# Delta-rule chunk on the Pool engine: first step's key product issued ahead of the feature normalisation, with the key scale applied to vbar

A Trainium2 kernel in raw Bass, reviewed for correctness before it was run.

## The reference

~~~python
import numpy as np
import jax
import jax.numpy as jnp
def _softmax(x, axis=-1):
    return jax.nn.softmax(x, axis=axis)
def _gelu(x):
    return jax.nn.gelu(x, approximate=True)
def _silu(x):
    return jax.nn.silu(x)
def _sigmoid(x):
    return jax.nn.sigmoid(x)
def _layernorm(x, axis=-1, eps=1e-05):
    m = jnp.mean(x, axis=axis, keepdims=True)
    v = jnp.var(x, axis=axis, keepdims=True)
    return (x - m) / jnp.sqrt(v + eps)
def _scatter_add(tgt, idx, src, axis=0):
    return tgt.at[idx].add(src)
def _segment_sum(src, seg, n):
    return jax.ops.segment_sum(src, seg, n)
kernel_name = 'mk_adaln_d2_jaxref_r8_344745'
def setup_inputs(seed: int=0):
    np.random.seed(seed)
    _w = jnp.asarray
    def _L0_attn_setup():
        import jax, jax.numpy as jnp
        import numpy as np
        D_MODEL = 128
        NUM_HEADS = 16
        DEPTH = D_MODEL // NUM_HEADS
        B, T = (2, 256)
        def _rope(x):
            H = x.shape[1]
            D = x.shape[-1]
            inv_freq = 1.0 / 10000.0 ** (jnp.arange(0, D, 2, dtype=jnp.float32) / D)
            freqs = jnp.arange(H, dtype=jnp.float32)[:, None] * inv_freq[None, :]
            sin = jnp.sin(freqs)[:, None, :]
            cos = jnp.cos(freqs)[:, None, :]
            x1 = x[..., ::2]
            x2 = x[..., 1::2]
            rot = jnp.stack([x1 * cos - x2 * sin, x1 * sin + x2 * cos], axis=-1)
            return rot.reshape(x.shape)
        key = jax.random.key(seed)
        k_x, k_wq, k_bq, k_wf, k_bf = jax.random.split(key, 5)
        lim_qkv = 1.0 / np.sqrt(D_MODEL)
        lim_fc = 1.0 / np.sqrt(D_MODEL)
        return {'x': jax.random.normal(k_x, (B, T, D_MODEL), dtype=jnp.float32), 'w_qkv': jax.random.uniform(k_wq, (D_MODEL, 3 * D_MODEL), jnp.float32, -lim_qkv, lim_qkv), 'b_qkv': jax.random.uniform(k_bq, (3 * D_MODEL,), jnp.float32, -lim_qkv, lim_qkv), 'w_fc': jax.random.uniform(k_wf, (D_MODEL, D_MODEL), jnp.float32, -lim_fc, lim_fc), 'b_fc': jax.random.uniform(k_bf, (D_MODEL,), jnp.float32, -lim_fc, lim_fc)}
    _L0_attn_in = _L0_attn_setup()
    def _L0_ffn_setup():
        import jax, jax.numpy as jnp
        import numpy as np
        H = 128
        I = 88
        E = 64
        TOP_K = 8
        NG = 8
        TOPK_GROUP = 4
        N_SHARED = 2
        ROUTED_SCALE = 2.5
        S_I = I * N_SHARED
        def _route(x, gate_w, gate_bias):
            T = x.shape[0]
            logits = x @ gate_w.T
            scores = jax.nn.sigmoid(logits)
            scores_for_choice = scores + gate_bias[None, :]
            grp = scores_for_choice.reshape(T, NG, E // NG)
            group_scores = jnp.sum(jax.lax.top_k(grp, 2)[0], axis=-1)
            _, gidx = jax.lax.top_k(group_scores, TOPK_GROUP)
            gmask = jnp.zeros((T, NG), dtype=scores.dtype).at[jnp.arange(T)[:, None], gidx].set(1.0)
            emask = jnp.repeat(gmask, E // NG, axis=1)
            masked = jnp.where(emask > 0, scores_for_choice, 0.0)
            _, topk_idx = jax.lax.top_k(masked, TOP_K)
            topk_w = jnp.take_along_axis(scores, topk_idx, axis=1)
            topk_w = topk_w / (jnp.sum(topk_w, axis=-1, keepdims=True) + 1e-20)
            topk_w = topk_w * ROUTED_SCALE
            rw = jnp.zeros((T, E), dtype=scores.dtype).at[jnp.arange(T)[:, None], topk_idx].add(topk_w)
            return rw
        def _mlp(x, gw, uw, dw):
            return jax.nn.silu(x @ gw.T) * (x @ uw.T) @ dw.T
        key = jax.random.key(seed)
        ks = jax.random.split(key, 10)
        sc = 0.02
        return {'hidden_states': jax.random.normal(ks[0], (1, 128, H), dtype=jnp.float32), 'gate_w': sc * jax.random.normal(ks[1], (E, H), dtype=jnp.float32), 'gate_bias': sc * jax.random.normal(ks[2], (E,), dtype=jnp.float32), 'Wg': sc * jax.random.normal(ks[3], (E, I, H), dtype=jnp.float32), 'Wu': sc * jax.random.normal(ks[4], (E, I, H), dtype=jnp.float32), 'Wd': sc * jax.random.normal(ks[5], (E, H, I), dtype=jnp.float32), 'Sg': sc * jax.random.normal(ks[6], (S_I, H), dtype=jnp.float32), 'Su': sc * jax.random.normal(ks[7], (S_I, H), dtype=jnp.float32), 'Sd': sc * jax.random.normal(ks[8], (H, S_I), dtype=jnp.float32)}
    _L0_ffn_in = _L0_ffn_setup()
    _L0_c = _w((lambda *s: np.random.randn(*s).astype(np.float32) * 0.05)(16, 128))
    _L0_wmod = _w((lambda *s: np.random.randn(*s).astype(np.float32) * 0.05)(128, 6 * 128) * 128 ** (-0.5))
    def _L1_attn_setup():
        import jax, jax.numpy as jnp
        import numpy as np
        HEADS = 16
        NU = 1
        EPS = 1e-06
        def dpfp(k):
            x = jax.nn.relu(jnp.concatenate([k, -k], axis=-1))
            x_rolled = jnp.concatenate([jnp.roll(x, i, axis=-1) for i in range(1, NU + 1)], axis=-1)
            x_repeat = jnp.concatenate([x] * NU, axis=-1)
            phi = x_repeat * x_rolled
            return phi / (jnp.sum(phi, axis=-1, keepdims=True) + EPS)
        key = jax.random.key(seed)
        ks = jax.random.split(key, 7)
        S, B, D, H = (512, 4, 128, HEADS)
        scale = 0.02
        return {'x': jax.random.normal(ks[0], (S, B, D), dtype=jnp.float32), 'Wq': jax.random.normal(ks[1], (D, D), dtype=jnp.float32) * scale, 'Wk': jax.random.normal(ks[2], (D, D), dtype=jnp.float32) * scale, 'Wv': jax.random.normal(ks[3], (D, D), dtype=jnp.float32) * scale, 'Wb': jax.random.normal(ks[4], (D, H), dtype=jnp.float32) * scale, 'Wo': jax.random.normal(ks[5], (D, D), dtype=jnp.float32) * scale, 'bo': jnp.zeros((D,), dtype=jnp.float32)}
    _L1_attn_in = _L1_attn_setup()
    def _L1_ffn_setup():
        import jax, jax.numpy as jnp
        import numpy as np
        TOP_K = 2
        key = jax.random.key(seed)
        ks = jax.random.split(key, 5)
        B, T, D, F, E = (2, 256, 128, 512, 8)
        x = jax.random.normal(ks[0], (B, T, D), dtype=jnp.float32)
        router_w = jax.random.normal(ks[1], (D, E + 1), dtype=jnp.float32) * 0.02
        router_b = jax.random.normal(ks[2], (E + 1,), dtype=jnp.float32) * 0.02
        w1 = jax.random.normal(ks[3], (E, D, F), dtype=jnp.float32) * 0.02
        w2 = jax.random.normal(ks[4], (E, F, D), dtype=jnp.float32) * 0.02
        return {'x': x, 'router_w': router_w, 'router_b': router_b, 'w1': w1, 'w2': w2}
    _L1_ffn_in = _L1_ffn_setup()
    _L1_c = _w((lambda *s: np.random.randn(*s).astype(np.float32) * 0.05)(16, 128))
    _L1_wmod = _w((lambda *s: np.random.randn(*s).astype(np.float32) * 0.05)(128, 6 * 128) * 128 ** (-0.5))
    _d = {'L0_attn_x': _L0_attn_in['x'], 'L0_attn_w_qkv': _L0_attn_in['w_qkv'], 'L0_attn_b_qkv': _L0_attn_in['b_qkv'], 'L0_attn_w_fc': _L0_attn_in['w_fc'], 'L0_attn_b_fc': _L0_attn_in['b_fc'], 'L0_ffn_gate_w': _L0_ffn_in['gate_w'], 'L0_ffn_gate_bias': _L0_ffn_in['gate_bias'], 'L0_ffn_Wg': _L0_ffn_in['Wg'], 'L0_ffn_Wu': _L0_ffn_in['Wu'], 'L0_ffn_Wd': _L0_ffn_in['Wd'], 'L0_ffn_Sg': _L0_ffn_in['Sg'], 'L0_ffn_Su': _L0_ffn_in['Su'], 'L0_ffn_Sd': _L0_ffn_in['Sd'], 'L0_c': _L0_c, 'L0_wmod': _L0_wmod, 'L1_attn_Wq': _L1_attn_in['Wq'], 'L1_attn_Wk': _L1_attn_in['Wk'], 'L1_attn_Wv': _L1_attn_in['Wv'], 'L1_attn_Wb': _L1_attn_in['Wb'], 'L1_attn_Wo': _L1_attn_in['Wo'], 'L1_attn_bo': _L1_attn_in['bo'], 'L1_ffn_router_w': _L1_ffn_in['router_w'], 'L1_ffn_router_b': _L1_ffn_in['router_b'], 'L1_ffn_w1': _L1_ffn_in['w1'], 'L1_ffn_w2': _L1_ffn_in['w2'], 'L1_c': _L1_c, 'L1_wmod': _L1_wmod}
    _x0 = _d['L0_attn_x']
    _d['L0_attn_x'] = jax.random.normal(jax.random.fold_in(jax.random.key(seed), 1), (16, 256, 128), dtype=_x0.dtype)
    del _x0
    return _d
def reference(L0_attn_x, L0_attn_w_qkv, L0_attn_b_qkv, L0_attn_w_fc, L0_attn_b_fc, L0_ffn_gate_w, L0_ffn_gate_bias, L0_ffn_Wg, L0_ffn_Wu, L0_ffn_Wd, L0_ffn_Sg, L0_ffn_Su, L0_ffn_Sd, L0_c, L0_wmod, L1_attn_Wq, L1_attn_Wk, L1_attn_Wv, L1_attn_Wb, L1_attn_Wo, L1_attn_bo, L1_ffn_router_w, L1_ffn_router_b, L1_ffn_w1, L1_ffn_w2, L1_c, L1_wmod):
    def _L0_attn_ref(x, w_qkv, b_qkv, w_fc, b_fc):
        import jax, jax.numpy as jnp
        import numpy as np
        D_MODEL = 128
        NUM_HEADS = 16
        DEPTH = D_MODEL // NUM_HEADS
        B, T = (2, 256)
        def _rope(x):
            H = x.shape[1]
            D = x.shape[-1]
            inv_freq = 1.0 / 10000.0 ** (jnp.arange(0, D, 2, dtype=jnp.float32) / D)
            freqs = jnp.arange(H, dtype=jnp.float32)[:, None] * inv_freq[None, :]
            sin = jnp.sin(freqs)[:, None, :]
            cos = jnp.cos(freqs)[:, None, :]
            x1 = x[..., ::2]
            x2 = x[..., 1::2]
            rot = jnp.stack([x1 * cos - x2 * sin, x1 * sin + x2 * cos], axis=-1)
            return rot.reshape(x.shape)
        Bs, Ts, C = x.shape
        H, D = (NUM_HEADS, DEPTH)
        qkv = x @ w_qkv + b_qkv
        qkv = qkv.reshape(Bs, Ts, 3, H, D)
        qkv = jnp.transpose(qkv, (2, 0, 3, 1, 4))
        q, k, v = (qkv[0], qkv[1], qkv[2])
        q = _rope(q)
        k = _rope(k)
        scores = jnp.einsum('bhtd,bhsd->bhts', q, k) / jnp.sqrt(jnp.float32(D))
        attn = jax.nn.softmax(scores, axis=-1)
        out = jnp.einsum('bhts,bhsd->bhtd', attn, v)
        out = jnp.transpose(out, (0, 2, 1, 3)).reshape(Bs, Ts, C)
        return out @ w_fc + b_fc
    def _L0_ffn_ref(hidden_states, gate_w, gate_bias, Wg, Wu, Wd, Sg, Su, Sd):
        import jax, jax.numpy as jnp
        import numpy as np
        H = 128
        I = 88
        E = 64
        TOP_K = 8
        NG = 8
        TOPK_GROUP = 4
        N_SHARED = 2
        ROUTED_SCALE = 2.5
        S_I = I * N_SHARED
        def _route(x, gate_w, gate_bias):
            T = x.shape[0]
            logits = x @ gate_w.T
            scores = jax.nn.sigmoid(logits)
            scores_for_choice = scores + gate_bias[None, :]
            grp = scores_for_choice.reshape(T, NG, E // NG)
            group_scores = jnp.sum(jax.lax.top_k(grp, 2)[0], axis=-1)
            _, gidx = jax.lax.top_k(group_scores, TOPK_GROUP)
            gmask = jnp.zeros((T, NG), dtype=scores.dtype).at[jnp.arange(T)[:, None], gidx].set(1.0)
            emask = jnp.repeat(gmask, E // NG, axis=1)
            masked = jnp.where(emask > 0, scores_for_choice, 0.0)
            _, topk_idx = jax.lax.top_k(masked, TOP_K)
            topk_w = jnp.take_along_axis(scores, topk_idx, axis=1)
            topk_w = topk_w / (jnp.sum(topk_w, axis=-1, keepdims=True) + 1e-20)
            topk_w = topk_w * ROUTED_SCALE
            rw = jnp.zeros((T, E), dtype=scores.dtype).at[jnp.arange(T)[:, None], topk_idx].add(topk_w)
            return rw
        def _mlp(x, gw, uw, dw):
            return jax.nn.silu(x @ gw.T) * (x @ uw.T) @ dw.T
        B, S, _ = hidden_states.shape
        x = hidden_states.reshape(B * S, H)
        rw = _route(x, gate_w, gate_bias)
        expert_out = jax.vmap(lambda gw_, uw_, dw_: _mlp(x, gw_, uw_, dw_))(Wg, Wu, Wd)
        routed = jnp.einsum('eth,te->th', expert_out, rw)
        shared = _mlp(x, Sg, Su, Sd)
        out = (routed + shared).reshape(B, S, H)
        return out
    def _L1_attn_ref(x, Wq, Wk, Wv, Wb, Wo, bo):
        import jax, jax.numpy as jnp
        import numpy as np
        HEADS = 16
        NU = 1
        EPS = 1e-06
        def dpfp(k):
            x = jax.nn.relu(jnp.concatenate([k, -k], axis=-1))
            x_rolled = jnp.concatenate([jnp.roll(x, i, axis=-1) for i in range(1, NU + 1)], axis=-1)
            x_repeat = jnp.concatenate([x] * NU, axis=-1)
            phi = x_repeat * x_rolled
            return phi / (jnp.sum(phi, axis=-1, keepdims=True) + EPS)
        S, B, D = x.shape
        H = HEADS
        dk = D // H
        d_dot = 2 * dk * NU
        q = dpfp((x @ Wq).reshape(S, B, H, dk))
        k = dpfp((x @ Wk).reshape(S, B, H, dk))
        v = (x @ Wv).reshape(S, B, H, dk)
        beta = jax.nn.sigmoid(x @ Wb).reshape(S, B, H, 1)
        W0 = jnp.zeros((B, H, dk, d_dot), dtype=x.dtype)
        def step(W, inputs):
            k_i, v_i, q_i, b_i = inputs
            v_bar = jnp.einsum('bhvk,bhk->bhv', W, k_i)
            W = W + jnp.einsum('bhv,bhk->bhvk', b_i * (v_i - v_bar), k_i)
            y = jnp.einsum('bhvk,bhk->bhv', W, q_i)
            return (W, y.reshape(B, H * dk))
        _, outputs = jax.lax.scan(step, W0, (k, v, q, beta))
        return outputs @ Wo + bo
    def _L1_ffn_ref(x, router_w, router_b, w1, w2):
        import jax, jax.numpy as jnp
        import numpy as np
        TOP_K = 2
        E = w1.shape[0]
        logits = x @ router_w + router_b
        probs = jax.nn.softmax(logits, axis=-1)
        top_v, top_i = jax.lax.top_k(probs, TOP_K)
        gates = jnp.sum(jax.nn.one_hot(top_i, E + 1, dtype=x.dtype) * top_v[..., None], axis=-2)
        h = jax.nn.gelu(jnp.einsum('btd,edf->ebtf', x, w1), approximate=False)
        y = jnp.einsum('ebtf,efd->ebtd', h, w2)
        out = jnp.einsum('bte,ebtd->btd', gates[..., :E], y) + gates[..., E:] * x
        return out
    x = L0_attn_x
    mod = (_silu(L0_c) @ L0_wmod).reshape(L0_c.shape[0], 6, 1, -1)
    sa, ca, ga, sb, cb, gb = (mod[:, 0], mod[:, 1], mod[:, 2], mod[:, 3], mod[:, 4], mod[:, 5])
    ga = (2 * (ga >= 0) - 1) * jnp.maximum(jnp.abs(ga), 0.25)
    gb = (2 * (gb >= 0) - 1) * jnp.maximum(jnp.abs(gb), 0.25)
    h = _layernorm(x, axis=-1) * (1 + ca) + sa
    x = x + ga * _L0_attn_ref(h, L0_attn_w_qkv, L0_attn_b_qkv, L0_attn_w_fc, L0_attn_b_fc)
    h = _layernorm(x, axis=-1) * (1 + cb) + sb
    x = x + gb * _L0_ffn_ref(h, L0_ffn_gate_w, L0_ffn_gate_bias, L0_ffn_Wg, L0_ffn_Wu, L0_ffn_Wd, L0_ffn_Sg, L0_ffn_Su, L0_ffn_Sd)
    mod = (_silu(L1_c) @ L1_wmod).reshape(L1_c.shape[0], 6, 1, -1)
    sa, ca, ga, sb, cb, gb = (mod[:, 0], mod[:, 1], mod[:, 2], mod[:, 3], mod[:, 4], mod[:, 5])
    ga = (2 * (ga >= 0) - 1) * jnp.maximum(jnp.abs(ga), 0.25)
    gb = (2 * (gb >= 0) - 1) * jnp.maximum(jnp.abs(gb), 0.25)
    h = _layernorm(x, axis=-1) * (1 + ca) + sa
    x = x + ga * _L1_attn_ref(h, L1_attn_Wq, L1_attn_Wk, L1_attn_Wv, L1_attn_Wb, L1_attn_Wo, L1_attn_bo)
    h = _layernorm(x, axis=-1) * (1 + cb) + sb
    x = x + gb * _L1_ffn_ref(h, L1_ffn_router_w, L1_ffn_router_b, L1_ffn_w1, L1_ffn_w2)
    return x
_drawn_inputs = setup_inputs
def setup_inputs(seed=0):
    import zlib
    import numpy as np
    out = dict(_drawn_inputs(seed))
    spreads = {'L1_attn_bo': (0.0, 1.255)}
    factors = {'L0_attn_w_qkv': 8.0,
     'L0_attn_b_qkv': 7.226,
     'L0_attn_w_fc': 5.91,
     'L0_attn_b_fc': 4.292,
     'L0_ffn_gate_w': 8.0,
     'L0_ffn_gate_bias': 8.0,
     'L0_ffn_Wg': 8.0,
     'L0_ffn_Wu': 8.0,
     'L0_ffn_Wd': 8.0,
     'L0_ffn_Sg': 8.0,
     'L0_ffn_Su': 8.0,
     'L0_ffn_Sd': 8.0,
     'L0_c': 3.705,
     'L0_wmod': 3.543,
     'L1_attn_Wq': 8.0,
     'L1_attn_Wk': 8.0,
     'L1_attn_Wv': 8.0,
     'L1_attn_Wb': 8.0,
     'L1_attn_Wo': 8.0,
     'L1_ffn_router_w': 3.577,
     'L1_ffn_router_b': 8.0,
     'L1_ffn_w1': 8.0,
     'L1_ffn_w2': 8.0}
    for name, (base, spread) in spreads.items():
        noise = np.random.default_rng([zlib.crc32(name.encode()), seed]).standard_normal(out[name].shape)
        drawn = base * np.exp(spread * noise) if base else spread * noise
        out[name] = jnp.asarray(drawn.astype(out[name].dtype))
    for name, factor in factors.items():
        out[name] = (out[name] * factor).astype(out[name].dtype)
    return out
~~~

## The kernel before

This version passed the check below.

Parts that the change does not touch are left out, as marked.

~~~python
from contextlib import ExitStack
import numpy as np
import concourse.bass as bass
from concourse import mybir
F32 = mybir.dt.float32
BF16 = mybir.dt.bfloat16
F32R = mybir.dt.float32r
ALU = mybir.AluOpType
ACT = mybir.ActivationFunctionType
AX = mybir.AxisListType
P = 128
D = 128
BATCH, SEQ = 16, 256
TOK = BATCH * SEQ
TILES = TOK // P
HEADS, DEPTH = 16, 8
LN_EPS = 1e-5
BANK = 512
def ds(start, size):
    return bass.ds(start, size)
PARTS = 3
PAIRS = PARTS * PARTS
ROWS = PAIRS * DEPTH
ROWS_M = ROWS + PARTS
HALF = HEADS // 2
GROUP = 4
GROUPS = HEADS // GROUP
BUFS = 3
PEELED = 4
FIRST = -3
STACK_DMAS = 2
OUT_DMAS = 2 * PARTS
VW = 32
def attention(nc, T, x_fm, x_tm, mod):
# ... lines 35 to 38 left out
    with ExitStack() as ctx:
        def sb(name, shape, dt=F32):
            return ctx.enter_context(nc.sbuf_tensor(name, shape, dt))
        def sem(name):
            return ctx.enter_context(nc.semaphore(name))
# ... lines 44 to 63 left out
        bounce = nc.dram_tensor("qk_parts", [BUFS, 2, PARTS, PARTS, DEPTH, HEADS, SEQ], BF16, kind="Internal").ap()
        nbounce = nc.dram_tensor("max_parts", [BUFS, 2, PARTS, HALF, SEQ], BF16, kind="Internal").ap()
# ... lines 66 to 101 left out
        def live(k):
# ... lines 103 to 105 left out
            }
        def heads(g, part=None):
            first = GROUP * g + (GROUP // 2 if part == 1 else 0)
            return range(first, first + (GROUP if part is None else GROUP // 2))
# ... lines 110 to 237 left out
        def _(dve):
# ... lines 239 to 248 left out
            def split_maxima(n, k, half):
# ... lines 250 to 254 left out
                if k >= 1:
                    dve.wait_ge(vn_done, n + 1) if half else dve.wait_ge(xt_done, n + 3)
                dve.wait_ge(max_done, HEADS * n + HALF * (half + 1))
                nc.vector.tensor_copy(to(0), whole).then_inc(msplit, 1)
                dve.wait_ge(msplit, c + 1)
                nc.vector.tensor_tensor(mrest[:], whole, to(0), ALU.subtract).then_inc(msplit, 1)
                dve.wait_ge(msplit, c + 2)
                nc.vector.tensor_copy(to(1), mrest[:]).then_inc(msplit, 1)
                dve.wait_ge(msplit, c + 3)
                nc.vector.tensor_tensor(mrest2[:], mrest[:], to(1), ALU.subtract).then_inc(msplit, 1)
                dve.wait_ge(msplit, c + 4)
                nc.vector.tensor_copy(to(2), mrest2[:]).then_inc(msplit, 1)
            def iteration(n, k):
# ... lines 268 to 284 left out
                if f["proj"]:
                    dve.wait_ge(part_ready, PARTS * (n + 2) + 1)
                    nc.vector.tensor_tensor(rest[:], qk[:], part[:, 0, :], ALU.subtract).then_inc(rest_ready, 1)
                maxima(n, k, 1)
                split_maxima(n, k, 0)
                if f["proj"]:
                    dve.wait_ge(part_ready, PARTS * (n + 2) + 2)
                    nc.vector.tensor_tensor(rest2[:], rest[:], part[:, 1, :], ALU.subtract).then_inc(rest_ready, 1)
                if f["tail"]:
                    dve.wait_ge(ot_done, n - 1)
                    ov = ps[:, 6:8, :].rearrange("p t (h c) -> p (t h) c", c=VW)
                    nc.vector.reciprocal(rden[:].rearrange("p t h -> p (t h)"), ov[:, :, DEPTH]).then_inc(rden_ready, 1)
                    dve.wait_ge(rden_ready, n - 1)
                    if k >= 3:
# ... lines 299 to 307 left out
        def _(act):
            def exps(n, k, g, part=None):
                for h in heads(g, part):
# ... lines 311 to 313 left out
                    nc.scalar.activation(pt[:, h % (2 * GROUP), :, :].rearrange("p s t -> p (s t)"), ps[:, P2[h % 2], :],
                                         ACT.Exp, scale=float(1.0 / np.sqrt(np.float32(DEPTH)))).then_inc(exp_done, 1)
            def cut(n, k, i):
                if i == 0:
# ... lines 318 to 323 left out
            def iteration(n, k):
# ... lines 325 to 359 left out
                if f["p1"] or f["xn"]:
                    act.wait_ge(xt_done, n + 4)
                    if f["xn"]:
                        b = n + 3
                        nc.scalar.activation(hb[:, (k + 3) % BUFS, :], ps[:, M0, 0:SEQ], ACT.Identity, bias=sa[:, ds(b, 1)],
                                             scale=ca1[:, ds(b, 1)]).then_inc(h_ready, 1)
                    if f["p1"]:
                        if k > 0:
# ... lines 368 to 378 left out
                if f["tail"]:
# ... lines 380 to 383 left out
                    nc.scalar.activation(upd[:], ps[:, M1, 0:SEQ], ACT.Identity, bias=ga_bfc[:, ds(b, 1)],
                                         scale=ga[:, ds(b, 1)]).then_inc(upd_ready, 1)
            run(act, iteration)
        @block.gpsimd
        def _(pool):
            def move_rows(n, k, half):
                pool.wait_ge(nrow_ready, 2 * n + half + 1)
                pool.sem_inc(rows_turn, 1)
                pool.dma_start(nbounce[k % BUFS, half].rearrange("i h t -> (i h) t"), npart[:]).then_inc(nrows_out, 16)
                pool.wait_ge(nrows_out, 16 * (2 * n + half + 1))
                pool.sem_inc(rows_turn, 1)
                pool.dma_start(qs[ROWS:ROWS_M, k % BUFS, HALF * half:HALF * (half + 1), :], nbounce[k % BUFS, half])\
                    .then_inc(nrows_in[half], 16)
            def iteration(n, k):
# ... lines 398 to 402 left out
                if f["tail"]:
                    b = n - 2
                    pool.wait_ge(upd_ready, n - 1)
                    cols = x_fm[:, ds(b * SEQ, SEQ)]
                    nc.gpsimd.tensor_tensor(cols, cols, upd[:], ALU.add).then_inc(x_added, 1)
            nc.gpsimd.memset(v1[:], 0.0).then_inc(filled, 1)
            pool.wait_ge(filled, 1)
            nc.gpsimd.memset(v1[:, :, :, :, DEPTH], 1.0).then_inc(filled, 1)
            pool.wait_ge(filled, 2)
            pool.wait_ge(T["x_fm_in"], 16)
            run(pool, iteration)
        @block.sync
# ... lines 415 to 448 left out
MODS = 6
def setup(nc, T, A):
    with ExitStack() as ctx:
        def sb(name, shape, dt=F32):
            return ctx.enter_context(nc.sbuf_tensor(name, shape, dt))
        def sem(name):
            return ctx.enter_context(nc.semaphore(name))
# ... lines 456 to 495 left out
        @block.gpsimd
        def _(pool):
            pool.memset(one[:], 1.0).then_inc(pool_done, 1)
            pool.memset(T["eps"][:], LN_EPS).then_inc(eps_set, 1)
        @block.scalar
        def _(act):
# ... lines 502 to 526 left out
        def _(dve):
# ... lines 528 to 534 left out
            nc.vector.tensor_tensor(T["mean"][:], me, mo, ALU.add).then_inc(step, 1)
            nc.vector.tensor_tensor(dm[:], me, mo, ALU.subtract).then_inc(step, 1)
            nc.vector.tensor_tensor(var[:], ve, vo, ALU.add).then_inc(step, 1)
            dve.wait_ge(step, 4)
# ... lines 539 to 576 left out
CHUNK = 512
CHUNKS = TOK // CHUNK
CT = CHUNK // P
CB = CHUNK // SEQ
class LayerNorm:
    def __init__(self, nc, ctx, name, T, xc, hc, nt, bank, part):
        self.nc, self.T, self.xc, self.hc, self.part = nc, T, xc, hc, part
        self.ps = T["psum"][:, bank, :]
        sb = lambda n, s: ctx.enter_context(nc.sbuf_tensor(f"{name}_{n}", s, F32))
# ... lines 586 to 589 left out
        sem = lambda n: ctx.enter_context(nc.semaphore(f"{name}_{n}"))
# ... lines 591 to 656 left out
class Steps:
    def __init__(self, eng, sem, base=0):
        self.eng, self.sem, self.base, self.n = eng, sem, base, 0
    def done(self, ins, wait=True):
        ins.then_inc(self.sem, 1)
        self.n += 1
        if wait:
            self.eng.wait_ge(self.sem, self.base + self.n)
EXPERTS, HIDDEN = 64, 88
EGROUPS, EPG = 8, 8
TOP_GROUPS = 4
ROUTED_SCALE = 2.5
EHALF = EXPERTS // 2
TAKEN = -1.0e30
UNMATCHED = -2.0e30
def route0(nc, T, A):
    x_fm, h_fm, ps = T["x_fm"], T["h_fm"], T["psum"]
    with ExitStack() as ctx:
        def sb(name, shape, dt=F32):
            return ctx.enter_context(nc.sbuf_tensor(name, shape, dt))
        def sem(name):
            return ctx.enter_context(nc.semaphore(name))
        xc, hc = sb("r0_xc", [P, 2, CHUNK]), sb("r0_hc", [P, 2, CHUNK])
        ln = [LayerNorm(nc, ctx, f"r0_ln{i}", T, xc[:, i, :], hc[:, i, :], sb(f"r0_nt{i}", [P, CT, D]), i, 1) for i in range(2)]
        LB = 6
        N = TILES * EXPERTS
# ... lines 683 to 686 left out
        G = TILES * EGROUPS
# ... lines 688 to 780 left out
        def _(dve):
# ... lines 782 to 830 left out
            for u in range(2):
                r = slice(u * TILES // 2, (u + 1) * TILES // 2)
                v.scalar_tensor_tensor(per_tile(w1)[:, r, :], per_tile(w1)[:, r, :], ROUTED_SCALE,
                                       rden[:, r].unsqueeze(2).broadcast_to([P, TILES // 2, EXPERTS]), ALU.mult, ALU.mult)\
                    .then_inc(weighted, 1)
            for c in range(1, CHUNKS, 2):
                dve.wait_ge(tr_done, c + 1)
                v.tensor_copy(cols(rw_fm, c)[0:EXPERTS], ps[0:EXPERTS, 2 + c % 4, :]).then_inc(tr_kept[1], 1)
ROUTED_TILES = EXPERTS * HIDDEN // P
SHARED_TILES, SHARED_ROWS = 2, HIDDEN
HT = ROUTED_TILES + SHARED_TILES
HALF_TILES = ROUTED_TILES // 2
LAG = 3
AHEAD = 3
HIDDEN_ALL = EXPERTS * HIDDEN + SHARED_TILES * SHARED_ROWS
KD = 2 * DEPTH
LT = SEQ // P
QKV1 = 3 * D + HEADS
DPFP_EPS = 1e-6
# ... lines 850 to 856 left out
SEL = HALF_TILES * P // 2
TOP1 = 2
EARLY_LOADS = ("wqkv", "wo", "wr", "b_r1")
FFN0_LOADS = len(EARLY_LOADS) + 4
ROUTER_STEPS = 15
WG, WU, WD = 0, HIDDEN_ALL, 2 * HIDDEN_ALL
WEIGHTS = 2 * HIDDEN_ALL + HT * D
FREE_G = (HIDDEN_ALL - T1 * P) // P
W_SLOTS = 5
RB_SLOTS = 4
# ... lines 867 to 872 left out
def slot_of(j):
    return j % 4 if j < HT - 10 else (j - (HT - 10)) % 5
def uses(slot, j):
    return sum(slot_of(i) == slot for i in range(j))
# ... lines 877 to 886 left out
def weights_at(T, at, width, rounded=""):
    tensor, start = (T["w_gu" + rounded], at) if at < WD else (T["w_d" + rounded], at - WD)
    return tensor[:, start:start + width]
NULL_AT = WD + P * (2 * T1 - 2 * FREE_G)
def experts(nc, T, A, out):
    x_fm, h_fm, ps, rw = T["x_fm"], T["h_fm"], T["psum"], T["rw"]
    wqkv, wo, wr = (T[k] for k in ("wqkv", "wo", "wr"))
    with ExitStack() as ctx:
        def sb(name, shape, dt=F32):
            return ctx.enter_context(nc.sbuf_tensor(name, shape, dt))
        def sem(name):
            return ctx.enter_context(nc.semaphore("e_" + name))
# ... lines 899 to 904 left out
        g1_dram = nc.dram_tensor("gates1_fm", [E1, TOK], F32, kind="Internal").ap()
        split = nc.dram_tensor("w_split", [HT, P, CHUNK], F32, kind="Internal").ap()
# ... lines 907 to 909 left out
        y_tm = sb("e_y", [P, CT, D])
        phi = sb("e_phi", [P, 2, CT, HEADS, KD])
        psum_r = prec = sb("e_prec", [P, 2 * CT * HEADS])
        vv = sb("e_v", [P, CT, D])
        beta = sb("e_beta", [P, CT, HEADS])
        state = sb("e_state", [P, LT, HEADS, DEPTH, KD])
        prod = sb("e_prod", [P, LT, HEADS, DEPTH, KD])
        vbar = sb("e_vbar", [P, LT, D])
        u = vbar
        raw = prod[:, 0].rearrange("p h v k -> p (h v k)").rearrange("p (q a k) -> p q a k", q=2, k=KD)
        mx, sm, rs = (sb(f"e_{n}", [P, CT]) for n in ("mx", "sm", "rs"))
        pr, w0, w1 = (sb(f"e_{n}", [P, CT, E1]) for n in ("pr", "w0", "w1"))
# ... lines 922 to 925 left out
        GB, UB, SIDE_B, ACC, SIDE = (0, 1), (2, 3, 4), 5, 6, 7
# ... lines 927 to 941 left out
        x_kept = sem("x_kept")
        pr_done = sem("pr_done")
        pr_kept = sem("pr_kept")
        beta_done = sem("beta_done")
        pool_step = sem("pool_step")
        u_step = sem("u_step")
        state_zero = sem("state_zero")
        phi_sum = sem("phi_sum")
        vbar_done = sem("vbar_done")
        added = sem("added")
        y_done = sem("y_done")
        yt_done = sem("yt_done")
        yfm_done = sem("yfm_done")
        wo_done = sem("wo_done")
        xb_done = sem("xb_done")
        xb_kept = sem("xb_kept")
        h1_kept = sem("h1_kept")
        lg1_done = sem("lg1_done")
        r_step = sem("r_step")
        router_turn = sem("router_turn")
        shifted = sem("shifted")
        exp_done = sem("exp_done")
        cut = sem("cut")
        g1t_done = sem("g1t_done")
        g1_kept = sem("g1_kept")
        g1_out = sem("g1_out")
        r1_in = [sem(f"r1_in{i}") for i in range(RB_SLOTS)]
        rn_in = sem("rn_in")
        split_out = [sem(f"split_out{s}") for s in range(W_SLOTS)]
        split_in = [sem(f"split_in{s}") for s in range(W_SLOTS)]
        rb_in = [sem(f"rb_in{s}") for s in range(RB_SLOTS)]
        w1h_done, w1l_done = sem("w1h_done"), sem("w1l_done")
        up1_done = sem("up1_done")
        gelu_done = sem("gelu_done")
        nh_done = sem("nh_done")
        m_done = sem("m_done")
        down1_done = sem("down1_done")
        acc1_read = sem("acc1_read")
        x_done = sem("x_done")
        stored = sem("stored")
        block = ctx.enter_context(nc.Block())
        PHI, NORM, PRODUCTS = 2, 3, 6
        KEY, OUTER, QUERY = (1, 2), (3, 4), (5, 6)
        POOL_STEPS = NORM + CB * PRODUCTS
        def pool_at(m, s, p):
            return POOL_STEPS * m + NORM + PRODUCTS * s + p
        V_SLOT = {24: (0, 0, 0), 25: (0, 0, 1), 26: (0, 1, 0), 27: (0, 1, 1),
                  38: (1, 0, 0), 39: (1, 0, 1), 40: (1, 1, 0), 41: (1, 1, 1)}
        ADD_SLOT = {29: (0, 0), 31: (0, 1), 43: (1, 0), 45: (1, 1)}
        Y_SLOT = {33: (0, 0, 0), 34: (0, 0, 1), 35: (0, 1, 0), 36: (0, 1, 1)}
        Y_LAST = {2: (1, 0, 0), 3: (1, 0, 1), 5: (1, 1, 0), 6: (1, 1, 1)}
        X_SLOT = 1
        def live(k):
            return {"a": 0 <= k - 1 < CHUNKS, "b": 0 <= k - 2 < CHUNKS}
        SPREAD = HT + 10
        def tile_of(p):
            return int(1.65 * p) if p <= SPREAD else int(1.65 * SPREAD) + p - SPREAD
        PEELED1 = 4
        assert tile_of(HT + 45) < T1 * PEELED1
        def beside(q, j, jobs):
            for p in range(2 * HT):
                if tile_of(p) == T1 * q + j:
                    jobs(CHUNKS + p // HT, CHUNKS + p // HT, p % HT)
        def run(eng, block0, block1):
            for c in range(3):
                block0(c, c)
            with eng.Fori(3, CHUNKS - 1) as c:
                block0(c, 3)
            block0(CHUNKS - 1, CHUNKS - 1)
            for q in range(PEELED1):
                block1(q, q)
            with eng.Fori(PEELED1, CHUNKS) as q:
                block1(q, PEELED1)
        def rows(j):
            return P if j < ROUTED_TILES else SHARED_ROWS
        def slot(j):
            return 3 if j == HT - 1 else j % 3
        def bank(j):
            return UB[1 if j == HT - 1 else j % 3]
        def freed(g, j):
            return g + 1 - (2 if j in (1, HT - 1) else 4 if j in (0, 2) else 3)
        def w_slot(j, i, w=slice(0, 2)):
            return w_slots[slot_of(j)].rearrange("p (i w c) -> p i w c", i=2, w=2)[:, i, w, 0:rows(j)]
        def gate_up(j):
            at = P * j if j < ROUTED_TILES else P * ROUTED_TILES + SHARED_ROWS * (j - ROUTED_TILES)
            return T["w_gu"][:].rearrange("p (w c) -> p w c", w=2)[:, :, at:at + rows(j)]
        def part(at):
            return weights_at(T, at, P, "_r")
        @block.sync
        def _(sp):
            def load_rb(c, j):
                if j >= ROUTED_TILES:
# ... lines 1034 to 1037 left out
                for first, last, e in owners(j):
                    sp.dma_start(rb[first:last, s, :], T["rw_dram"][e:e + 1, c * CHUNK:(c + 1) * CHUNK].broadcast_to([last - first, CHUNK]))\
                        .then_inc(rb_in[s], 16)
            def store_gates(m):
                sp.wait_ge(g1_kept, m + 1)
                sp.dma_start(cols(g1_dram, m), gt[0:E1, :]).then_inc(g1_out, 16)
            def gates_of(c, e):
                return g1_dram[e:e + 1, c * CHUNK:(c + 1) * CHUNK].broadcast_to([P, CHUNK])
            def store_rows(c):
                sp.wait_ge(x_done, c + 1)
# ... lines 1048 to 1054 left out
            for c in range(1, CHUNKS):
                for j in range(HT):
                    sp.wait_ge(ur_done, HT * c + j - 3)
                    sp.dma_start(w_slots[slot_of(j)].bitcast(F32), split[j]).then_inc(split_in[slot_of(j)], 16)
                    load_rb(c, j)
                    if j == 40 and c >= 2:
                        store_gates(c - 2)
                if c == 1:
                    sp.dma_start(weights_at(T, w1_low(0), T1 * P), A["w1"]).then_inc(T["ffn1_loaded"], 16)
                    sp.dma_start(weights_at(T, w2_low(0), T1 * P), A["w2"]).then_inc(T["ffn1_loaded"], 16)
            for c in range(CHUNKS):
                if c in (2, 4):
                    store_gates(CHUNKS - 2 if c == 2 else CHUNKS - 1)
                sp.wait_ge(g1_out, 16 * (c + 1))
                for e in range(NE1):
                    n = NE1 * c + e
                    if n < RB_SLOTS:
                        sp.wait_ge(gu_done, ROUTED_TILES * CHUNKS)
                    else:
                        sp.wait_ge(m_done, F1T * (n - RB_SLOTS + 1))
                    sp.dma_start(rb[:, e % RB_SLOTS, :], gates_of(c, e)).then_inc(r1_in[e % RB_SLOTS], 16)
                    if e == 0:
                        if c > 0:
                            sp.wait_ge(nh_done, c)
                        sp.dma_start(rb_null, gates_of(c, NE1)).then_inc(rn_in, 16)
                    if e == RB_SLOTS and c > 0:
                        store_rows(c - 1)
            store_rows(CHUNKS - 1)
            sp.wait_ge(stored, 16 * CHUNKS)
        @block.tensor
        def _(pe):
# ... lines 1086 to 1090 left out
            def down(c, j, k):
                if j == 0 and k > 0:
                    pe.wait_ge(x_new, c)
                pe.wait_ge(hm_done, HT * c + j + 1)
# ... lines 1095 to 1098 left out
            def tile(c, j, k):
                r, g = rows(j), HT * c + j
                if j == 0 and k > 0:
                    down(c - 1, HT - 3, k)
                    down(c - 1, HT - 2, k)
                if j == 0:
                    pe.wait_ge(hl_done, c + 1)
                if k == 0:
                    pe.wait_ge(wl_done, j + 1)
                else:
                    s = slot_of(j)
                    pe.wait_ge(split_in[s], 16 * uses(s, HT) * (c - 1) + 16 * (uses(s, j) + 1))
# ... lines 1111 to 1113 left out
                if j >= LAG:
                    down(c, j - LAG, k)
                elif k > 0 and j == 1:
                    down(c - 1, HT - 1, k)
                if k > 0 or j >= 3:
# ... lines 1119 to 1121 left out
            def project(m, t):
                if t == 0:
                    pe.wait_ge(ln_a.h, m + 1)
                else:
                    pe.wait_ge(pr_kept, CT * m + t)
                pe.matmul(side[:, 0:QKV1], hc[:, t * P:(t + 1) * P], wqkv[:], start=True, stop=True).then_inc(pr_done, 1)
            def jobs(c, k, j):
                f = live(k)
                if f["a"]:
                    m = c - 1
                    if j == 4:
                        pe.wait_ge(x_new, m + 1)
                        if k > 1:
                            pe.wait_ge(beta_done, m)
                        ln_a.pe_x(pe)
                    if j == 10:
# ... lines 1138 to 1216 left out
        def _(act):
# ... lines 1218 to 1224 left out
            def w1_highs(j):
                if j == 0:
                    act.wait_ge(T["ffn1_loaded"], 32)
                if j in (0, 2 * FREE_G):
                    act.wait_ge(wl_done, HT) if j == 0 else act.wait_ge(acc_done, CHUNKS)
                a(part(w1_high(j)), weights_at(T, w1_low(j), P), ACT.Copy).then_inc(w1h_done, 1)
            def jobs(c, k, j):
                f = live(k)
                if f["a"]:
# ... lines 1234 to 1246 left out
                    if 12 <= j < 12 + CT:
                        t = j - 12
                        if t == 0 and k > 1:
                            act.wait_ge(y_done, 2 * CT * m)
                            act.wait_ge(pool_step, POOL_STEPS * m)
                        act.wait_ge(pr_done, CT * m + t + 1)
                        qk = side[:, 0:2 * D].rearrange("p (q h d) -> p q h d", q=2, d=DEPTH)
# ... lines 1254 to 1257 left out
                        if t == CT - 1:
                            act.wait_ge(pr_kept, CT * m + CT)
                            a(beta[:], beta[:], ACT.Sigmoid).then_inc(beta_done, 1)
                if f["b"]:
                    m = c - 2
# ... lines 1263 to 1329 left out
        def _(dve):
            v = nc.vector
            def h_low(n, c):
                dve.wait_ge(hh_done, n + 1)
                v.tensor_tensor(h_lo[:], cols(h_fm, c), h_hi[:].bitcast(F32), ALU.subtract).then_inc(hl_done, 1)
            def weights_low(n, j):
                dve.wait_ge(wh_done, n)
                v.tensor_tensor(w_slot(j, 1), gate_up(j), w_slot(j, 0).bitcast(F32), ALU.subtract).then_inc(wl_done, 1)
            def low_of(low, high, high_done, low_done, j):
                dve.wait_ge(high_done, j + 1)
                v.tensor_tensor(part(low(j)), weights_at(T, low(j), P), part(high(j)).bitcast(F32), ALU.subtract).then_inc(low_done, 1)
            def product_sum(out, z, half):
                at = slice(half * D // 2, (half + 1) * D // 2)
                return v.tensor_reduce(out[:, at], prod[:, z].rearrange("p h v k -> p (h v) k")[:, at], AX.X, ALU.add)
            def y_sum(m, s, z, half):
                dve.wait_ge(pool_step, pool_at(m, s, QUERY[z]))
                product_sum(y_tm[:, LT * s + z, :], z, half).then_inc(y_done, 1)
            def router(m):
                s = Steps(dve, r_step, ROUTER_STEPS * m)
                over = lambda ap: ap.unsqueeze(2).broadcast_to([P, CT, E1])
                lg = side_b[:, 0:CT * E1].rearrange("p (t e) -> p t e", e=E1)
                s.done(v.tensor_tensor(w1[:], lg, T["b_r1"][:].unsqueeze(1).broadcast_to([P, CT, E1]), ALU.add))
                s.done(v.tensor_reduce(mx[:], w1[:], AX.X, ALU.max))
                v.tensor_tensor(w0[:], w1[:], over(mx[:]), ALU.subtract).then_inc(shifted, 1)
                return s
            def router_gates(m, s):
                over = lambda ap: ap.unsqueeze(2).broadcast_to([P, CT, E1])
                dve.wait_ge(exp_done, m + 1)
                s.done(v.tensor_reduce(sm[:], pr[:], AX.X, ALU.add))
# ... lines 1359 to 1374 left out
            def jobs(c, k, j):
                f = live(k)
                if f["a"]:
# ... lines 1378 to 1392 left out
                    if j in (18, 19):
                        dve.wait_ge(pool_step, POOL_STEPS * m + PHI)
                        at = slice((j - 18) * CT * HEADS, (j - 17) * CT * HEADS)
                        v.tensor_reduce(psum_r[:, at], phi[:].rearrange("p q t h k -> p (q t h) k")[:, at], AX.X, ALU.add).then_inc(phi_sum, 1)
                    if j == 19:
                        dve.wait_ge(phi_sum, 4 * m + 2)
                        v.tensor_scalar(psum_r[:], psum_r[:], DPFP_EPS, None, ALU.add).then_inc(phi_sum, 1)
                        dve.wait_ge(phi_sum, 4 * m + 3)
                        v.reciprocal(prec[:], psum_r[:]).then_inc(phi_sum, 1)
                    if j in V_SLOT:
                        s, z, half = V_SLOT[j]
                        dve.wait_ge(pool_step, pool_at(m, s, KEY[z]))
                        product_sum(vbar[:, z, :], z, half).then_inc(vbar_done, 1)
                    if j in ADD_SLOT:
                        s, z = ADD_SLOT[j]
                        dve.wait_ge(pool_step, pool_at(m, s, OUTER[z]))
                        v.tensor_tensor(state[:, z], state[:, z], prod[:, z], ALU.add).then_inc(added, 1)
                    if j in Y_SLOT:
                        if j == min(Y_SLOT) and k > 1:
                            dve.wait_ge(yt_done, m)
                        y_sum(m, *Y_SLOT[j])
# ... lines 1414 to 1441 left out
            def block0(c, k):
                for j in range(HT):
# ... lines 1444 to 1447 left out
                    if j < ROUTED_TILES:
# ... lines 1449 to 1453 left out
                        v.tensor_tensor(hm[:, slot(j), :], ps[:, bank(j), :], act_g[:, j % 2, :], ALU.mult).then_inc(hm_done, 1)
                    else:
                        dve.wait_ge(silu_done, g + 1)
                        v.tensor_tensor(hm[0:r, slot(j), :], ps[0:r, bank(j), :], act_g[0:r, j % 2, :], ALU.mult).then_inc(hm_done, 1)
                    if j == HT - 1:
                        h_low(c + 1, c + 1 if k < CHUNKS - 1 else 0)
                    if k == 0 and j < HT - AHEAD:
                        weights_low(g + AHEAD + 1, j + AHEAD)
                    if k == CHUNKS - 1 and j >= HT - AHEAD:
                        low_of(w1_low, w1_high, w1h_done, w1l_done, j + AHEAD - HT)
                    if j != X_SLOT:
                        jobs(c, k, j)
            def result(m):
                dve.wait_ge(down1_done, T1 * (m + 1))
                v.tensor_tensor(null, ps[:, ACC, :], null, ALU.add).then_inc(acc1_read, 1)
                dve.wait_ge(acc1_read, m + 1)
                for i in range(CB):
                    b = CB * m + i
                    x = cols(x_fm, b, SEQ)
                    ins = v.scalar_tensor_tensor(x, null[:, i * SEQ:(i + 1) * SEQ], T["gate"][:, 3, ds(b, 1)], x, ALU.mult, ALU.add)
                ins.then_inc(x_done, 1)
            def block1(c, k):
                for j in range(T1):
                    e, g = j // F1T, T1 * c + j
                    if j == 0 and k > 0:
                        h_low(CHUNKS + c, c)
                    dve.wait_ge(gelu_done, g + 1)
                    if j % F1T == 0:
                        dve.wait_ge(r1_in[e % RB_SLOTS], 16 * (NE1 // RB_SLOTS) * c + 16 * (e // RB_SLOTS + 1))
                    if k > 0 or j >= RING1:
                        dve.wait_ge(down1_done, g - RING1 + 1)
                    v.tensor_tensor(hm[:, j % RING1, :], ps[:, GU1[j % 2], :], rb[:, e % RB_SLOTS, :], ALU.mult).then_inc(m_done, 1)
                    if k == 0:
                        if j + AHEAD < T1:
                            low_of(w1_low, w1_high, w1h_done, w1l_done, j + AHEAD)
                    if k > 0 and j == LAG1 - 1:
                        result(c - 1)
                    if j == 2 * LAG1:
                        dve.wait_ge(rn_in, 16 * c + 16)
                        v.tensor_tensor(null, rb_null, cols(h_fm, c), ALU.mult).then_inc(nh_done, 1)
                    beside(c, j, jobs) if k < PEELED1 else None
            for j in range(AHEAD):
                weights_low(j + 1, j)
            h_low(0, 0)
            run(dve, block0, block1)
            result(CHUNKS - 1)
        @block.gpsimd
        def _(pool):
            tt = nc.gpsimd.tensor_tensor
            nc.gpsimd.memset(state[:], 0.0).then_inc(state_zero, 1)
            pool.wait_ge(state_zero, 1)
            wide = lambda ap: ap.unsqueeze(3).broadcast_to([P, HEADS, DEPTH, KD])
            tall = lambda ap: ap.unsqueeze(2).broadcast_to([P, HEADS, DEPTH, KD])
            heads = lambda ap: ap.rearrange("p (h v) -> p h v", v=DEPTH)
            PIECES = 4
            def pieces(out, x, y, op):
                n = out.shape[1] // PIECES
                for i in range(PIECES):
                    at = slice(n * i, n * (i + 1))
                    ins = tt(out[:, at], x[:, at], y[:, at], op)
                return ins
            def chunk(m, first):
                base = POOL_STEPS * m
                pool.wait_ge(pr_kept, CT * m + CT)
                r, o = raw.rearrange("p q a k -> p (q a) k"), phi[:].rearrange("p q t h k -> p (q t h) k")
                pieces(o[:, :, 1:KD], r[:, :, 1:KD], r[:, :, 0:KD - 1], ALU.mult).then_inc(pool_step, 1)
                tt(o[:, :, 0], r[:, :, 0], r[:, :, KD - 1], ALU.mult).then_inc(pool_step, 1)
                pool.wait_ge(phi_sum, 4 * m + 4)
                pieces(o, o, prec[:].unsqueeze(2).broadcast_to([P, 2 * CT * HEADS, KD]), ALU.mult).then_inc(pool_step, 1)
                pool.wait_ge(pool_step, base + NORM)
                pool.wait_ge(beta_done, m + 1)
                for s in range(CB):
                    at = base + NORM + PRODUCTS * s
                    for z in range(LT):
                        if not (first and s == 0):
                            pool.wait_ge(y_done, 2 * (CT * m + LT * s - LT + z + 1))
                        pieces(prod[:, z], state[:, z], tall(phi[:, 1, LT * s + z]), ALU.mult).then_inc(pool_step, 1)
                    for z in range(LT):
                        t = LT * s + z
                        uz, key = u[:, z, :], phi[:, 1, t]
                        pool.wait_ge(vbar_done, 2 * (CT * m + t + 1))
                        tt(uz, vv[:, t, :], vbar[:, z, :], ALU.subtract).then_inc(u_step, 1)
                        pool.wait_ge(u_step, 2 * (CT * m + t) + 1)
                        tt(heads(uz), heads(uz), beta[:, t, :].unsqueeze(2).broadcast_to([P, HEADS, DEPTH]), ALU.mult).then_inc(u_step, 1)
                        pool.wait_ge(u_step, 2 * (CT * m + t) + 2)
                        pieces(prod[:, z], wide(heads(uz)), tall(key), ALU.mult).then_inc(pool_step, 1)
                    for z in range(LT):
                        t = LT * s + z
                        pool.wait_ge(added, CT * m + t + 1)
                        pieces(prod[:, z], state[:, z], tall(phi[:, 0, t]), ALU.mult).then_inc(pool_step, 1)
                    pool.wait_ge(pool_step, at + PRODUCTS)
            chunk(0, True)
            with pool.Fori(1, CHUNKS) as m:
                chunk(m, False)
PI_ALL = 2 * DEPTH // 2
NAMES = ("ones", "x_fm", "x_tm", "c_fm", "wmod", "w_qk", "b_qk", "w_v", "b_v", "w_fc", "b_fc", "b_o", "ident", "rot", "ident_bf",
         "gate_w", "gate_b", "wg", "wu", "wd", "sd", "wqkv", "wo", "wr", "b_r1", "w1", "w2")
def adaln_two_blocks(nc, *args):
    A, out = dict(zip(NAMES, args[:-1])), args[-1]
    with ExitStack() as ctx:
        T = {}
        def sb(name, shape, dt=F32, scope=ctx):
            T[name] = scope.enter_context(nc.sbuf_tensor(name, shape, dt))
        def second_name(name, shape):
            T[name + "_r"] = nc.alloc_sbuf_tensor_at(name + "_r", shape, F32R, offset=nc.sbuf_base - 4 * shape[1])
        for name, shape in dict(x_fm=[P, TOK], h_fm=[P, TOK], ident=[P, P], bq_col=[P, 1], bk_col=[P, 1], bv_col=[P, 1],
                                bfc_col=[P, 1], bo_col=[P, 1], shift=[P, 4, BATCH], scale1=[P, 4, BATCH], gate=[P, 4, BATCH],
                                eps=[P, 1], ga_bfc=[P, BATCH], ga_bo=[P, BATCH], wqkv=[P, QKV1], wo=[P, D], wr=[P, E1], b_r1=[P, E1]).items():
            sb(name, shape)
        sb("ident_bf", [P, P], BF16)
        T["x_tm"] = T["h_fm"]
        T["psum"] = ctx.enter_context(nc.psum_tensor("psum", [P, 8, BANK], F32))
        for name in ("x_fm_in", "ffn0_loaded", "ffn1_loaded"):
            T[name] = ctx.enter_context(nc.semaphore(name))
        sb("w_gu", [P, WD])
        second_name("w_gu", [P, WD])
        with ExitStack() as first:
            for name, shape in dict(mean=[P, TILES], rstd=[P, TILES], w_qk=[P, 2 * D], w_v=[P, D], w_fc=[P, D]).items():
                sb(name, shape, scope=first)
            T["ones"] = A["ones"]
            setup(nc, T, A)
            attention(nc, T, T["x_fm"], T["x_tm"],
                      (T["scale1"][:, 0, :], T["shift"][:, 0, :], T["gate"][:, 0, :], T["ga_bfc"][:, :]))
        sb("w_d", [P, WEIGHTS - WD])
        second_name("w_d", [P, WEIGHTS - WD])
        sb("sel_buf", [P, RING1 * CHUNK])
        second_name("sel_buf", [P, RING1 * CHUNK])
        sb("rw", [P, 2, TOK], BF16)
        T["rw_dram"] = nc.dram_tensor("rw_fm", [EXPERTS, TOK], F32, kind="Internal").ap()
        route0(nc, T, A)
        experts(nc, T, A, out)
def layout(i):
# ... lines 1586 to 1593 left out
    a["wmod"] = f(np.stack([i["L0_wmod"], i["L1_wmod"]]).transpose(1, 0, 2))
    a["w_qk"] = f(w[:, :2 * D].reshape(D, 2, HEADS, DEPTH).transpose(0, 1, 3, 2).reshape(D, 2 * D))
    a["b_qk"] = f(b[:2 * D].reshape(2, HEADS, DEPTH).transpose(0, 2, 1).reshape(1, 2 * D))
    a["w_v"] = f(w[:, 2 * D:])
    a["b_v"] = f(b[2 * D:].reshape(D, 1))
# ... lines 1599 to 1601 left out
    a["ident"] = np.eye(P, dtype=np.float32)
    inv = (1.0 / 10000.0 ** (np.arange(0, DEPTH, 2, dtype=np.float32) / DEPTH)).astype(np.float32)
    ang = (np.arange(HEADS, dtype=np.float32)[:, None] * inv[None, :]).astype(np.float32).T
    a["rot"] = f(np.broadcast_to(np.stack([np.tile(np.cos(ang), (2, 1)), np.tile(np.sin(ang), (2, 1))]), (P, 2, PI_ALL, HEADS)))
    a["ident_bf"] = np.eye(P).astype(bf16)
    a["ones"] = np.ones((PARTS, HEADS * SEQ)).astype(bf16)
    a["gate_w"] = f(i["L0_ffn_gate_w"].T)
    a["gate_b"] = f(np.broadcast_to(i["L0_ffn_gate_bias"], (P, EXPERTS)))
    for name, w, s in (("wg", "Wg", "Sg"), ("wu", "Wu", "Su")):
        rows = np.concatenate([i["L0_ffn_" + w].reshape(EXPERTS * HIDDEN, D), i["L0_ffn_" + s]])
# ... lines 1612 to 1616 left out
    a["wr"] = i["L1_ffn_router_w"]
    a["b_r1"] = f(np.broadcast_to(i["L1_ffn_router_b"], (P, E1)))
    a["w1"] = f(i["L1_ffn_w1"].reshape(NE1, D, F1T, P).transpose(1, 0, 2, 3).reshape(D, T1 * P))
    a["w2"] = f(i["L1_ffn_w2"].reshape(NE1, F1T, P, D).transpose(2, 0, 1, 3).reshape(P, T1 * D))
    return a
def kernel(**inputs):
# ... lines 1623 to 1627 left out
    args = [nc.dram_tensor(f"in_{name}", arrays[f"in_{name}"].shape, mybir.dt.from_np(arrays[f"in_{name}"].dtype),
                           kind="ExternalInput").ap() for name in NAMES]
    args.append(nc.dram_tensor("out", (D, TOK), F32, kind="ExternalOutput").ap())
# ... lines 1631 to 1634 left out
~~~

## The change

In each chunk of the second block's linear attention, Pool used to wait for the reciprocal feature sums and normalise `phi` before forming the first step's state-times-key products. The change forms those products from raw `phi`, so they overlap the DVE sums, and then normalises `phi` in place for everything that follows. Because the key product is linear in the key, the missing factor is applied afterwards by multiplying the small `vbar` tile by `prec` per head. The DVE slots that reduce the products move from 24–27 to 20–23, and the `pool_step` and `u_step` counts are renumbered to match.

~~~diff
--- before.py
+++ after.py
@@ -983,10 +983,10 @@
         PHI, NORM, PRODUCTS = 2, 3, 6
         KEY, OUTER, QUERY = (1, 2), (3, 4), (5, 6)
         POOL_STEPS = NORM + CB * PRODUCTS
         def pool_at(m, s, p):
-            return POOL_STEPS * m + NORM + PRODUCTS * s + p
-        V_SLOT = {24: (0, 0, 0), 25: (0, 0, 1), 26: (0, 1, 0), 27: (0, 1, 1),
+            return POOL_STEPS * m + NORM + PRODUCTS * s + p - (1 if s == 0 and p in KEY else 0)
+        V_SLOT = {20: (0, 0, 0), 21: (0, 0, 1), 22: (0, 1, 0), 23: (0, 1, 1),
                   38: (1, 0, 0), 39: (1, 0, 1), 40: (1, 1, 0), 41: (1, 1, 1)}
         ADD_SLOT = {29: (0, 0), 31: (0, 1), 43: (1, 0), 45: (1, 1)}
         Y_SLOT = {33: (0, 0, 0), 34: (0, 0, 1), 35: (0, 1, 0), 36: (0, 1, 1)}
         Y_LAST = {2: (1, 0, 0), 3: (1, 0, 1), 5: (1, 1, 0), 6: (1, 1, 1)}
@@ -1505,8 +1505,9 @@
             wide = lambda ap: ap.unsqueeze(3).broadcast_to([P, HEADS, DEPTH, KD])
             tall = lambda ap: ap.unsqueeze(2).broadcast_to([P, HEADS, DEPTH, KD])
             heads = lambda ap: ap.rearrange("p (h v) -> p h v", v=DEPTH)
             PIECES = 4
+            U_STEPS = 2 * CT + LT
             def pieces(out, x, y, op):
                 n = out.shape[1] // PIECES
                 for i in range(PIECES):
                     at = slice(n * i, n * (i + 1))
@@ -1517,26 +1518,34 @@
                 pool.wait_ge(pr_kept, CT * m + CT)
                 r, o = raw.rearrange("p q a k -> p (q a) k"), phi[:].rearrange("p q t h k -> p (q t h) k")
                 pieces(o[:, :, 1:KD], r[:, :, 1:KD], r[:, :, 0:KD - 1], ALU.mult).then_inc(pool_step, 1)
                 tt(o[:, :, 0], r[:, :, 0], r[:, :, KD - 1], ALU.mult).then_inc(pool_step, 1)
-                pool.wait_ge(phi_sum, 4 * m + 4)
-                pieces(o, o, prec[:].unsqueeze(2).broadcast_to([P, 2 * CT * HEADS, KD]), ALU.mult).then_inc(pool_step, 1)
-                pool.wait_ge(pool_step, base + NORM)
-                pool.wait_ge(beta_done, m + 1)
+                pool.wait_ge(pool_step, base + PHI)
                 for s in range(CB):
                     at = base + NORM + PRODUCTS * s
                     for z in range(LT):
                         if not (first and s == 0):
                             pool.wait_ge(y_done, 2 * (CT * m + LT * s - LT + z + 1))
                         pieces(prod[:, z], state[:, z], tall(phi[:, 1, LT * s + z]), ALU.mult).then_inc(pool_step, 1)
+                    if s == 0:
+                        pool.wait_ge(phi_sum, 4 * m + 4)
+                        pieces(o, o, prec[:].unsqueeze(2).broadcast_to([P, 2 * CT * HEADS, KD]), ALU.mult).then_inc(pool_step, 1)
+                        pool.wait_ge(pool_step, base + PHI + LT + 1)
+                        pool.wait_ge(beta_done, m + 1)
                     for z in range(LT):
                         t = LT * s + z
                         uz, key = u[:, z, :], phi[:, 1, t]
+                        turn = U_STEPS * m + 2 * t + (z if s == 0 else LT)
                         pool.wait_ge(vbar_done, 2 * (CT * m + t + 1))
-                        tt(uz, vv[:, t, :], vbar[:, z, :], ALU.subtract).then_inc(u_step, 1)
-                        pool.wait_ge(u_step, 2 * (CT * m + t) + 1)
+                        if s == 0:
+                            scale = prec[:, (CT + t) * HEADS:(CT + t + 1) * HEADS]
+                            tt(heads(uz), heads(uz), scale.unsqueeze(2).broadcast_to([P, HEADS, DEPTH]), ALU.mult).then_inc(u_step, 1)
+                            turn = turn + 1
+                            pool.wait_ge(u_step, turn)
+                        tt(uz, vv[:, t, :], uz, ALU.subtract).then_inc(u_step, 1)
+                        pool.wait_ge(u_step, turn + 1)
                         tt(heads(uz), heads(uz), beta[:, t, :].unsqueeze(2).broadcast_to([P, HEADS, DEPTH]), ALU.mult).then_inc(u_step, 1)
-                        pool.wait_ge(u_step, 2 * (CT * m + t) + 2)
+                        pool.wait_ge(u_step, turn + 2)
                         pieces(prod[:, z], wide(heads(uz)), tall(key), ALU.mult).then_inc(pool_step, 1)
                     for z in range(LT):
                         t = LT * s + z
                         pool.wait_ge(added, CT * m + t + 1)
~~~

## The check

The check is the build for the chip, then a run in the instruction-level simulator with its race detector on. The run must end, and the outputs must be finite and agree with the reference within bounds. The ways it can end:

A. it passes
B. a data race: two accesses to the same memory (SBUF, PSUM or DRAM) that nothing orders, a PSUM bank conflict among them
C. a semaphore race: a wait that different increments can meet, or an increment or clear that is not ordered with a wait and can change what the wait sees
D. deadlock or hang: instructions wait on each other for ever, whether the build finds the cycle, the simulator stops, or the run times out
E. NaN or inf turns up in an output or on the way
F. wrong values: finite, but they differ from the reference by more than the check allows
G. a read of memory that was never written or still holds another tile's data, or an access out of bounds
H. the build refuses the kernel: no space, an operand or instruction that the hardware rules do not allow, or a check of the builder such as low-precision accumulation
I. the chip stops the program with an error

## The review, before the run

**`pool_step` counts.** In one chunk Pool now increments in this order:
- PHI gives 1 and 2.
- KEY for s=0 gives 3 and 4.
- Normalise gives 5.
- OUTER gives 6 and 7, QUERY gives 8 and 9.
- s=1 gives 10 to 15.

`pool_at(m,0,KEY)` gives 3+1-1=3 and 3+2-1=4. OUTER, QUERY and all of s=1 keep their values. `base + PHI + LT + 1` is base+5, which is the normalise. The total is still 15, so ACT's `act.wait_ge(pool_step, POOL_STEPS * m)` still holds.

**`u_step` counts.** s=0 makes 3 increments for each of two z, and s=1 makes 2 for each, so 10 = `U_STEPS`. The starting values of `turn` are 0, 3, 6 and 8 plus 10m. The last wait of each tile is 3, 6, 8 and 10. Every wait equals the increments issued so far, for m=0 and inside the Fori.

**`prod[:, 0]` is also `raw`.** PHI reads `raw`, and KEY z=0 now follows closely and overwrites it. `pool.wait_ge(pool_step, base + PHI)` closes this, and it also orders KEY's read of `phi` after PHI's writes. The previous chunk's readers of `prod` are covered by the unchanged `y_done` waits.

**`phi`, DVE against Pool.** Both DVE reductions read raw `phi` at j=18 and 19. Normalise waits for `phi_sum` 4m+4, which comes after both reductions, the epsilon add and the reciprocal. KEY only reads `phi` alongside them.

**`phi`, Pool against Pool.** This place deserves the least trust. KEY reads `phi[:, 1, 0]` and `phi[:, 1, 1]`, then `pieces(o, o, prec...)` overwrites them with no wait for base+4. The `phi_sum` wait does not imply that KEY is finished. It is a write after a read on one in-order engine.

The Trainium skill's GPSIMD Engine Reference gives each core its own 16 partitions and describes the hazard as reading what a different core wrote. Here every access stays in the same partition, so each core does its KEY read before its later write. The remaining risk is a detector that demands a semaphore even for this case. The later reads of normalised `phi`, by OUTER onward, are protected by the base+5 wait.

**`vbar`/`u`.** DVE writes each half after KEY[z]. Pool waits `vbar_done` 2(4m+t+1) before the in-place scale. Scale, subtract and beta multiply each have a wait between them. DVE's next write to `vbar` waits on KEY of s=1 (base+10), after OUTER has read `u`.

**`prec` lifetime.** It aliases `psum_r` and is now read later, by the scale. DVE rewrites it in the next chunk only after base'+PHI, which Pool reaches after those reads have been waited on. The slice `(CT + t) * HEADS` matches the (q t h) order with q=1.

**Deadlock.** DVE at j=20 needs only KEY z=0. That needs `pr_kept` (ACT, j=12–15) and `y_done` from `Y_LAST` (j=2–6), both earlier in DVE's own order. Normalise needs `phi_sum` from j=19, and the `vbar` steps after it need `beta_done` from ACT at j=15. Pool waits on `vbar_done` only after issuing both KEY products. The same order holds for jobs run through `beside`.

**Shapes and build.** The scale broadcast has the same form as the beta one. In-place Pool operands existed before. The new waits are affine in m like the old ones.

**Numerics.** sum(W·phi)·r equals sum(W·phi·r) up to fp32 rounding. At s=1 KEY reads normalised `phi` and no scale is applied, so nothing is scaled twice. A zero feature sum gives 0·1e6 = 0. Rounding could flip a near-tied top-2 choice, but this is unlikely.

Chances: A 0.74, B 0.14, C 0.02, D 0.03, E 0.01, F 0.03, G 0.01, H 0.015, I 0.005.

Forecast: A

## The result

The version failed with a data race.

~~~text
RaceCondition: Single-core race (core 0)
WRITE(e_phi) without proper synchronization with prior op READ(e_phi) which is Pool instruction #96, but this WRITE is only synchronized with Pool instructions through #95.
Prior Instruction I-16325 :  PL TensorTensor wait:S[e_pool_step]>=2 out=[dt.float32@e_prod_set:[[4096, 128], [1, 512]]] in=[dt.float32@e_state_set:[[4096, 128], [1, 512]], dt.float32@e_phi_set+1024:[[2048, 128], [16, 4], [0, 8], [1, 16]]] op=AluOpType.mult 
Current Instruction I-16336 :  PL TensorTensor out=[dt.float32@e_phi_set+1024:[[2048, 128], [1, 512]]] in=[dt.float32@e_phi_set+1024:[[2048, 128], [1, 512]], dt.float32@e_prec_set+64:[[128, 128], [1, 32], [0, 16]]] op=AluOpType.mult 
~~~

## The repair

A later version passed the same check. Against the failing version:

~~~diff
--- before.py
+++ after.py
@@ -1522,18 +1522,19 @@
                 pool.wait_ge(pool_step, base + PHI)
                 for s in range(CB):
                     at = base + NORM + PRODUCTS * s
                     for z in range(LT):
                         if not (first and s == 0):
                             pool.wait_ge(y_done, 2 * (CT * m + LT * s - LT + z + 1))
                         pieces(prod[:, z], state[:, z], tall(phi[:, 1, LT * s + z]), ALU.mult).then_inc(pool_step, 1)
                     if s == 0:
                         pool.wait_ge(phi_sum, 4 * m + 4)
+                        pool.wait_ge(pool_step, base + PHI + LT)
                         pieces(o, o, prec[:].unsqueeze(2).broadcast_to([P, 2 * CT * HEADS, KD]), ALU.mult).then_inc(pool_step, 1)
                         pool.wait_ge(pool_step, base + PHI + LT + 1)
                         pool.wait_ge(beta_done, m + 1)
                     for z in range(LT):
                         t = LT * s + z
                         uz, key = u[:, z, :], phi[:, 1, t]
                         turn = U_STEPS * m + 2 * t + (z if s == 0 else LT)
                         pool.wait_ge(vbar_done, 2 * (CT * m + t + 1))
                         if s == 0:
~~~

## Why

The fault is a write after a read inside Pool's own stream, with no semaphore wait that orders the two.

In the failing version the order for s=0 is as follows. `pieces(prod[:, z], state[:, z], tall(phi[:, 1, LT * s + z]), ALU.mult)` runs for z=0 and z=1 and reads raw `phi`. Then comes `pool.wait_ge(phi_sum, 4 * m + 4)`, and then `pieces(o, o, prec[:]...)` overwrites all of `phi` in place.

**The two instructions.** `phi` is `[P, 2, CT, HEADS, KD]`, which is 2·4·16·16 = 2048 elements per partition, so q=1 starts at 1024.
- The prior instruction reads `e_phi_set+1024` with `[16, 4], [0, 8], [1, 16]`: `phi[:, 1, 0]`, heads 0 to 3. It writes the first 512 elements of `e_prod_set`. That is the first of the four pieces of the z=0 key product. Its wait, `e_pool_step>=2`, is `base + PHI` with base 0, so it belongs to the peeled chunk m=0.
- The current instruction writes `e_phi_set+1024`, 512 elements, with `e_prec_set+64`. Normalisation splits 128 rows into four pieces of 32, so row 64 begins the third piece. It covers q=1, t=0 and t=1, exactly the two tiles that the key products read.

The first two pieces write q=0, which no key product reads. That is why the report falls on the third.

**Why nothing orders them.** The key products raise `pool_step` to base+3 and base+4. Before the write, Pool has waited on `pool_step` only to base+2. The other wait, `phi_sum`, comes from DVE, whose reductions waited for `POOL_STEPS * m + PHI`, again base+2. So neither route covers these key products. Read against this, "through #95" is the end of PHI and #96 is the first key piece. The wait for base+5 follows the write and cannot help. DVE's `vbar_done` does depend on the key products, but Pool waits for it only after normalising.

Before the change the normalisation came first, and the key products followed `pool.wait_ge(pool_step, base + NORM)`. Swapping them turned a guarded read after write into an unguarded write after read.

**The repair.** It is one line: `pool.wait_ge(pool_step, base + PHI + LT)` ahead of the normalising `pieces`. The value is base+2+2 = base+4, reached when the last piece of the z=1 product completes. Both products are then finished before any piece of `phi` is overwritten. In the Fori, base is 15m, so the same line covers every later chunk. It adds a real ordering and does not hide the access from the detector.

The renumbered `pool_at`, the moved `V_SLOT`, the `u_step` turns and the added scale on `vbar` are untouched by the repair. The repaired version passes with them, so they carry no fault that this check sees.

By the same reading, a wait for base+3 alone would leave the z=1 reads open (not run). The tool stopped at its first report, so it does not show the Fori trips failing, nor whether the values would have been right without the wait. What the extra wait costs in time is not shown either.

## On a chip

Probably only the checker objects: the Trainium skill's "GPSIMD Engine Reference" has each core serve its own 16 partitions and start the next instruction when its share of the previous one is finished, and both accesses here stay within a partition. The measured hazard on that page is a read of partitions that a different core wrote, which this is not. No chip run is shown, so this rests on that page and the access patterns alone.

## The review in hindsight

The review found the exact spot and the exact missing wait, "with no wait for base+4", called it the place that deserves the least trust, and then forecast A with B at 0.14. It named the cause and chose another letter.

"It is a write after a read on one in-order engine" is true; the step that went wrong is taking it as nearly enough and treating a stricter detector as a "remaining risk". That argues about the chip. The check is a race detector, and whether it accepts program order on Pool was assumed, not looked for.

The code held evidence. In `attention`, Pool issues `nc.gpsimd.memset(v1[:], 0.0).then_inc(filled, 1)`, then `pool.wait_ge(filled, 1)`, then a second memset into the same tile. That is one engine and the same partitions with nothing read, and still there is a wait. In `chunk`, the other place where Pool overwrites `phi` that it has read, the next chunk's PHI, is preceded by `pool.wait_ge(pool_step, at + PRODUCTS)`. Such self-waits in a kernel that passes are no proof that program order does not count, since a wait may be spare, but they are evidence for it, and the one overwrite of `phi` without a wait should have raised B well above 0.14.

The counts, the `u_step` turns, the deadlock trace and the numerics hold up: the repaired version passes with all of them unchanged.

## What to carry to other kernels

When a change moves an in-place update after new readers of the same buffer, look for a write after a read, also where reader and writer are on one engine. In this report the race detector did not take Pool's program order as ordering a write after a read: look for a wait, direct or through another engine, whose count covers every earlier reader. A wait on another engine's semaphore covers the waiting engine's own earlier work no further than that other engine had waited for, directly or through others, so trace it back to a number. Judge what the check will accept separately from what the chip would do.
